# A change to a kernel

A Trainium2 kernel in raw Bass. Each change is traced through the code before it is run; then its result is given, and at the end why.

## The inputs

From the reference program:

~~~python
kernel_name = 'mk_flamingo_gated_d1_seqx_r4_f62d6f'
~~~

The reference program's inputs, by name, type and shape:

~~~text
x: float32 [16, 100, 512]
ctx_2048: float32 [16, 361, 512]
mask_BxS2_bf1: bool [16, 361]
g_xattn: float32 [1]
g_ffn: float32 [1]
L0_xattn_Wq: float32 [512, 512]
L0_xattn_Wk: float32 [512, 128]
L0_xattn_Wv: float32 [512, 128]
L0_xattn_Wo: float32 [512, 512]
L0_ffn_w_gate: float32 [2048, 512]
L0_ffn_w_up: float32 [2048, 512]
L0_ffn_w_down: float32 [512, 2048]
L0_ffn_ln_weight: float32 [2048]
~~~

## The kernel

This version passes the check below. Parts that the changes do not touch are left out, as marked.

~~~python
from contextlib import ExitStack
import concourse.bass as bass
from concourse import mybir
F32 = mybir.dt.float32
F32R = mybir.dt.float32r
BF16 = mybir.dt.bfloat16
U8 = mybir.dt.uint8
ALU = mybir.AluOpType
ACT = mybir.ActivationFunctionType
AX_X = mybir.AxisListType.X
P = 128
B, SQ, D = 16, 100, 512
SK = 361
SKP = SK + 1
G, HPG, DH = 4, 4, 32
H = G * HPG
HQ = HPG * SQ
C = D // P
F = 2048
FC = F // P
NJ = F // 512
T = B * SQ
NT, TAIL = T // P, T % P
KT = 121
KT_AT = [0, 120, 240]
KT_USED = [120, 120, 121]
UNITS = len(KT_AT) * G
PAIRS = H // 2
ROWS_S = 3 * DH + 5
ROWS = ROWS_S + 2
XG = 4
WCH = 3 * C
QCH = 1024
QN = WCH * F // QCH
MASKED = float(2 ** 100)
ROUND = float(1.5 * 2 ** 23)
LN_EPS, Q_EPS, RMS_EPS = 1e-5, 1e-5, 1e-6
UNIT_AT = {3: [0, 1, 2], 4: [3, 4, 5], 5: [6, 7], 6: [8, 9], 7: [10, 11]}
PV_AT = {5: 0, 7: 1}
def flamingo_block(nc, x, ctx_t, mask, gates, wq, wk, wv, wo, w_ffn, ln_w, alibi_q, alibi_k, eye, out):
    base = (nc.sbuf_base + 31) // 32 * 32
    place = [base]
    def at(offset, name, shape, dt):
        return nc.alloc_sbuf_tensor_at(name, shape, dt, offset=offset)
    def size(shape, dt):
        n = 2 if dt == BF16 else 4
        for s in shape[1:]:
            n *= s
        return (n + 31) // 32 * 32
    def new(name, shape, dt):
        t = at(place[0], name, shape, dt)
        place[0] += size(shape, dt)
        return t
    def over(start, *specs):
        got = []
        for name, shape, dt in specs:
            got.append(at(start, name, shape, dt))
            start += size(shape, dt)
        return got, start
    ident = new("ident", [P, P], F32)
# ... lines 61 to 66 left out
    o_t = new("o_t", [P, HPG, T], F32)
    r_v = place[0]
    v_all = new("v_all", [KT, B, 3 * P], F32)
    r_c = place[0]
    ct = [new(f"ct{i}", [P, C, SKP], F32) for i in range(2)]
    cth = new("cth", [P, C, SKP], F32R)
    ctl = new("ctl", [P, C, SKP], F32R)
    khl = [new(f"khl{i}", [P, 2, SK], F32R) for i in range(2)]
    wk_f = new("wk_f", [P, C, P], F32)
    wv_f = new("wv_f", [P, C, P], F32)
    wk_h = new("wk_h", [P, C, P], F32R)
# ... lines 78 to 80 left out
    qs = [new(f"qs{i}", [ROWS, G, HQ], F32R) for i in range(3)]
    ks = [new(f"ks{i}", [ROWS, G, SKP], F32R) for i in range(3)]
    v_slot = [new(f"v_slot{i}", [KT, 3 * P], F32) for i in range(3)]
    r_p = place[0]
    p_t = new("p_t", [KT, UNITS, HQ], F32)
# ... lines 86 to 101 left out
    assert e <= r_c + 4 * size([P, C, SKP], F32)
    (mask_u, mask_r), e = over(e, ("mask_u", [B, SK], U8), ("mask_r", [B, SK], F32R))
    assert e <= r_c + 4 * size([P, C, SKP], F32)
    nm_h = new("nm_h", [H, SQ], F32R)
    nm_l = new("nm_l", [H, SQ], F32R)
    row_max = new("row_max", [SQ, H], F32)
    inv_sum = new("inv_sum", [P, HQ], F32)
    assert place[0] <= nc.sbuf_usable_end
    end_all = place[0]
    (wo_f, wo_h, wo_l, lnw, oh, ol), e = over(
        r_v, ("wo_f", [P, HPG, D], F32), ("wo_h", [P, HPG, D], F32R), ("wo_l", [P, HPG, D], F32R),
# ... lines 113 to 123 left out
    def cols(n):
        used[0] += n
        assert used[0] <= small.shape[1]
        return small[:, used[0] - n:used[0]]
# ... lines 128 to 140 left out
    f_dq = [cols(1), cols(1)]
    w_half_g, w_gu, w_dg = cols(1), cols(1), cols(1)
    q_scratch = nc.dram_tensor("q_scratch", [B, 2, P, HQ], F32, kind="Internal").ap()
    k_scratch = nc.dram_tensor("k_scratch", [B, 2, P, SK], F32, kind="Internal").ap()
    m_scratch = nc.dram_tensor("m_scratch", [B, SK], F32, kind="Internal").ap()
    x_rows = x.rearrange("b q d -> (b q) d")
    out_rows = out.rearrange("b q d -> (b q) d")
    ctx = ExitStack()
    with ctx:
        def psum(name, shape):
            return ctx.enter_context(nc.psum_tensor(name, shape, F32))
        def sem(name):
            return ctx.enter_context(nc.semaphore(name))
        bank = [psum(f"bank{i}", [P, 512]) for i in range(4)]
        wide = [psum(f"wide{i}", [P, 2, 512]) for i in range(2)]
# ... lines 156 to 185 left out
        kh_ready, kl_ready = sem("kh_ready"), sem("kl_ready")
        k_stored = [sem(f"k_stored{i}") for i in range(2)]
        qk_in = [sem(f"qk_in{i}") for i in range(3)]
        s_done, s_maxed = sem("s_done"), sem("s_maxed")
        max_turned, nmh_ready, nml_ready, nm_in = sem("max_turned"), sem("nmh_ready"), sem("nml_ready"), sem("nm_in")
        st_done, exp_done = sem("st_done"), sem("exp_done")
        pv_done, inv_ready, o_ready = sem("pv_done"), sem("inv_ready"), sem("o_ready")
        lnw_in = sem("lnw_in")
        xb_in = [sem(f"xb_in{i}") for i in range(2)]
        oh_ready, ol_ready, wo_done = sem("oh_ready"), sem("ol_ready"), sem("wo_done")
# ... lines 196 to 206 left out
        def pairs_loop(eng, first, count, step):
            with eng.Fori(0, count // 2) as i:
                for j in range(2):
                    step(i * 2 + (first + j), (first + j) % 2, i + (first + j) // 2)
        def triples_loop(eng, first, count, step):
            with eng.Fori(0, count // 3) as i:
                for j in range(3):
                    step(i * 3 + (first + j), (first + j) % 3, i + (first + j) // 3)
        block = ctx.enter_context(nc.Block())
        @block.sync
        def _(sp):
# ... lines 218 to 220 left out
            def load_x(s, par, turn):
                if not (isinstance(s, int) and s < 2):
                    sp.wait_ge(xt_done, (s - 1) * C)
                sp.dma_start(xt[par][:, :, :], x[bass.ds(s * XG, XG)].rearrange("b q d -> q b d")).then_inc(x_in[par], 16)
            def load_abs(n, par, turn):
                if not (isinstance(n, int) and n < 2):
                    sp.wait_ge(abs_done, n - 1)
                sp.dma_start(abs_in[par][:, :], w_ffn[bass.ds(n, 1)].rearrange("o p f -> p (o f)")).then_inc(abs_loaded[par], 16)
# ... lines 229 to 252 left out
            def load_ct(b, par):
                if not (isinstance(b, int) and b < 2):
                    sp.wait_ge(v_done, b - 1)
                    sp.wait_ge(ctl_ready, b - 1)
                sp.dma_start(ct[par][:, :, 0:SK], ctx_t[bass.ds(b, 1)].rearrange("o (c p) s -> p (o c) s", p=P)).then_inc(ct_in[par], 16)
# ... lines 258 to 261 left out
            def store_k(b, par):
                sp.wait_ge(kh_ready, b + 1)
                sp.wait_ge(kl_ready, b + 1)
                sp.dma_start(k_scratch[bass.ds(b, 1)].rearrange("o t p n -> p (o t) n"), khl[par][:, :, :].bitcast(F32)).then_inc(k_stored[par], 16)
            def ctx_step(b, par, turn):
                load_ct(b + 2, par)
                store_k(b, par)
            pairs_loop(sp, 0, B - 2, ctx_step)
            for b in (B - 2, B - 1):
                store_k(b, b % 2)
            def load_qk(b, slot):
                for part, t in enumerate((0, 1, 0)):
                    sp.dma_start(qs[slot][32 * part:32 * part + 32, :, :].bitcast(F32),
                                 q_scratch[bass.ds(b, 1), t].rearrange("o (g d) n -> d (o g) n", d=DH)).then_inc(qk_in[slot], 16)
                for part, t in enumerate((0, 0, 1)):
                    sp.dma_start(ks[slot][32 * part:32 * part + 32, :, 0:SK].bitcast(F32),
                                 k_scratch[bass.ds(b, 1), t].rearrange("o (g d) n -> d (o g) n", d=DH)).then_inc(qk_in[slot], 16)
                sp.dma_start(ks[slot][100:101, :, 0:SK].bitcast(F32),
                             m_scratch[bass.ds(b, 1)].rearrange("(o g) n -> o g n", g=1).broadcast_to([1, G, SK])).then_inc(qk_in[slot], 16)
                sp.dma_start(v_slot[slot][:, :], v_all[:, bass.ds(b, 1), :].rearrange("p o n -> p (o n)")).then_inc(qk_in[slot], 16)
            sp.wait_ge(q_stored, 16 * B)
            for i in range(2):
                sp.wait_ge(k_stored[i], 16 * (B // 2))
            sp.wait_ge(alibi_set, 6)
            sp.wait_ge(v_ready, B)
            load_qk(0, 0)
            load_qk(1, 1)
            def store_max(b, slot):
                sp.wait_ge(nml_ready, b + 1)
                for r, part in ((ROWS_S, nm_h), (ROWS_S + 1, nm_l)):
                    sp.dma_start(qs[slot][r:r + 1, :, :].bitcast(F32).rearrange("p g (h q) -> p (g h) q", h=HPG),
                                 part[:, :].bitcast(F32)).then_inc(nm_in, 16)
            def attention_step(b, slot, turn):
                store_max(b, slot)
                if not (isinstance(b, int) and b + 2 >= B):
                    if not (isinstance(b, int) and b == 0):
                        sp.wait_ge(pv_done, b * 3)
                    load_qk(b + 2, (slot + 2) % 3)
            attention_step(0, 0, 0)
            triples_loop(sp, 1, 12, attention_step)
            for b in range(13, B):
                attention_step(b, b % 3, b // 3)
            sp.wait_ge(o_ready, B)
            sp.dma_start(wo_f[:, :, :], wo).then_inc(wo_in, 16)
            sp.dma_start(lnw[:, :], ln_w.rearrange("(a n) -> a n", a=1).broadcast_to([P, F])).then_inc(lnw_in, 16)
            def load_xb(t, par, rows=P):
                if not (isinstance(t, int) and t < 2):
                    sp.wait_ge(x1_ready, t - 1)
                sp.dma_start(xb[par][0:rows, :], x_rows[bass.ds(t * P, rows)]).then_inc(xb_in[par], 16)
            load_xb(0, 0)
            load_xb(1, 1)
            def store_out(t, par, rows=P):
                sp.wait_ge(out_ready, t + 1)
                sp.dma_start(out_rows[bass.ds(t * P, rows)], ob[par][0:rows, :]).then_inc(out_stored[par], 16)
            def ffn_step(t, par, turn):
                load_xb(t + 2, par)
                store_out(t, par)
# ... lines 319 to 327 left out
            def passed():
                pool.sem_inc(pool_passed, 1)
            def x_rstd(s, par, turn):
                pool.wait_ge(mv_done, (s + 1) * XG)
                passed()
                nc.gpsimd.tensor_scalar(var_eps[par][0:SQ, :], mv[par][0:SQ, 1:2 * XG:2], LN_EPS, None, ALU.add).then_inc(var_set, 1)
                pool.wait_ge(var_set, s + 1)
                nc.gpsimd.tensor_tensor(rstd[par][0:SQ, :], var_eps[par][0:SQ, :],
                                        minus_half[0:SQ, :].broadcast_to([SQ, XG]), ALU.pow).then_inc(rstd_set, 1)
# ... lines 337 to 355 left out
                def load_quant(par, turn):
                    nc.gpsimd.dma_start(quant_in[par][:, :], w_ffn[bass.ds(turn, 1), :, par * QCH:(par + 1) * QCH]
                                        .rearrange("o p f -> p (o f)")).then_inc(quant_loaded[par], 16)
# ... lines 359 to 367 left out
            def ln_rstd(t, rows=P):
                pool.wait_ge(ln_step, t * 2 + 2)
                passed()
                nc.gpsimd.tensor_scalar(f_ve[0:rows], f_mv[0:rows, 1:2], LN_EPS, None, ALU.add).then_inc(f_rstd_set, 1)
                pool.wait_ge(f_rstd_set, t * 2 + 1)
                nc.gpsimd.tensor_tensor(f_rstd[0:rows], f_ve[0:rows], minus_half[0:rows], ALU.pow).then_inc(f_rstd_set, 1)
            def o_low(t, rows=P):
                pool.wait_ge(oh_ready, t + 1)
                nc.gpsimd.tensor_tensor(ol[:, :, 0:rows], o_t[:, :, bass.ds(t * P, rows)], oh[:, :, 0:rows].bitcast(F32),
                                        ALU.subtract).then_inc(ol_ready, 1)
            def round_xn(t, rows=P):
                pool.wait_ge(scales_ready, t + 1)
                if not (isinstance(t, int) and t == 0):
                    pool.wait_ge(xq_turned, t)
                passed()
                nc.gpsimd.tensor_scalar(xq_f[0:rows, :], xn[0:rows, :], f_s[0:rows], 127.0, ALU.mult, ALU.min).then_inc(xq_step, 1)
                pool.wait_ge(xq_step, t + 1)
                passed()
                nc.gpsimd.tensor_scalar(xq_f[0:rows, :], xq_f[0:rows, :], -128.0, ROUND, ALU.max, ALU.add).then_inc(xq_rounded, 1)
            def weigh(t, rows=P):
                for j in range(NJ):
                    pool.wait_ge(h_done, t * NJ + (j + 1))
                    if j == 0 and not (isinstance(t, int) and t == 0):
                        pool.wait_ge(y_step, t)
                    c = slice(512 * j, 512 * j + 512)
                    nc.gpsimd.tensor_tensor(z[0:rows, c], h2[0:rows, c], lnw[0:rows, c], ALU.mult).then_inc(z_done, 1)
            def rms(t, rows=P):
                pool.wait_ge(rms_var_set, t + 1)
                nc.gpsimd.tensor_tensor(f_r[0:rows], f_var[0:rows], minus_half[0:rows], ALU.pow).then_inc(rms_set, 1)
            def keep_x1(t, par, turn, rows=P):
                pool.wait_ge(x1_ready, t + 1)
                if not (isinstance(t, int) and t < 2):
                    pool.wait_ge(out_stored[par], turn * 16)
                passed()
                nc.gpsimd.tensor_copy(ob[par][0:rows, :], x1[par][0:rows, :]).then_inc(x1_kept, 1)
            def ffn_step(t, par, turn, ahead=P):
                if ahead:
                    o_low(t + 1, ahead)
                    ln_rstd(t + 1, ahead)
                    round_xn(t + 1, ahead)
                rows = P if ahead else TAIL
                weigh(t, rows)
                rms(t, rows)
                keep_x1(t, par, turn, rows)
# ... lines 412 to 420 left out
        def _(act):
            def copy_high(dst, src, scale=1.0):
                return nc.scalar.activation(dst, src, ACT.Identity, scale=scale)
# ... lines 424 to 428 left out
            def x_step(s, par, turn):
# ... lines 430 to 439 left out
                for h in range(HPG):
# ... lines 441 to 443 left out
                    copy_high(qhl[:, :, 0, h * SQ:(h + 1) * SQ], bank4[h][:, 0:HQ].rearrange("p (b q) -> p b q", b=XG),
                              scale=float(DH) ** -0.5).then_inc(qh_ready, 1)
            for s in range(B // XG):
                x_step(s, s % 2, s // 2)
            def ctx_step(b, par, turn):
                act.wait_ge(ct_in[par], turn * 16 + 16)
                if not (isinstance(b, int) and b == 0):
                    act.wait_ge(k_done, b)
                copy_high(cth[:, :, :], ct[par][:, :, :]).then_inc(cth_ready, 1)
                act.wait_ge(v_done, b + 1)
                copy_high(v_all[:, bass.ds(b, 1), :].rearrange("p o n -> p (o n)"), bank[2 + par][0:KT, 0:3 * P]).then_inc(v_ready, 1)
                act.wait_ge(k_done, b + 1)
                if not (isinstance(b, int) and b < 2):
                    act.wait_ge(k_stored[par], turn * 16)
                copy_high(khl[par][:, 0, :], bank[par][:, 0:SK]).then_inc(kh_ready, 1)
            act.wait_ge(pads_set, 1)
            ctx_step(0, 0, 0)
            ctx_step(1, 1, 0)
            pairs_loop(act, 2, B - 2, ctx_step)
            def exps(b, first=False):
                for j in range(UNITS):
                    act.wait_ge(st_done, b * UNITS + (j + 1))
                    if j % G == 0 and not first:
                        act.wait_ge(pv_done, b * 3 - (2 - j // G))
                    nc.scalar.activation(p_t[:, j, :], bank[j % 2][0:KT, 0:HQ], ACT.Exp).then_inc(exp_done, 1)
            def negate_max(b, first=False):
                act.wait_ge(max_turned, b + 1)
                if not first:
                    act.wait_ge(nm_in, b * 32)
                copy_high(nm_h[:, :], wide[1][0:H, 0, 0:SQ], scale=-1.0).then_inc(nmh_ready, 1)
            negate_max(0, first=True)
            exps(0, first=True)
            negate_max(1)
            def attention_step(b, slot, turn):
                exps(b - 1)
                negate_max(b)
            with act.Fori(2, B) as b:
                attention_step(b, 0, 0)
            exps(B - 1)
            def o_high(t, rows=P):
                if isinstance(t, int) and t == 0:
                    act.wait_ge(o_ready, B)
                else:
                    act.wait_ge(wo_done, t)
                copy_high(oh[:, :, 0:rows], o_t[:, :, bass.ds(t * P, rows)]).then_inc(oh_ready, 1)
            def xq_out(t, rows=P):
                act.wait_ge(xq_turned, t + 1)
                nc.scalar.activation(xq[:, :, 0:rows], bank[2][:, :].rearrange("p (c n) -> p c n", c=C)[:, :, 0:rows],
                                     ACT.Identity, bias=minus_round).then_inc(xq_ready, 1)
# ... lines 493 to 503 left out
            def square(t, j, rows):
                act.wait_ge(h_done, t * NJ + (j + 1))
                if not (isinstance(t, int) and t == 0 and j == 0):
                    act.wait_ge(sq_done, t * NJ + j)
                if j == 0 and not (isinstance(t, int) and t == 0):
                    act.wait_ge(rms_var_set, t)
                nc.scalar.activation(sq_junk[0:rows, :], h2[0:rows, 512 * j:512 * j + 512], ACT.Square,
                                     accum_out=f_ssq[0:rows, j:j + 1]).then_inc(sq_done, 1)
            def yq_out(t, rows=P):
                for n in range(FC // 4):
                    act.wait_ge(y_turned, t * 4 + (n + 1))
                    if n == 0 and not (isinstance(t, int) and t == 0):
                        act.wait_ge(down_done, t)
                    nc.scalar.activation(yq[:, 4 * n:4 * n + 4, 0:rows],
                                         bank[2 + (n + 1) % 2][:, :].rearrange("p (c n) -> p c n", c=4)[:, :, 0:rows],
                                         ACT.Identity, bias=minus_round).then_inc(yq_ready, 1)
# ... lines 520 to 523 left out
            def ffn_step(t, par, turn, ahead=P, last=True):
                rows = P if ahead else TAIL
                if ahead:
                    o_high(t + 1, ahead)
                silu(t, par, rows)
                if ahead:
                    xq_out(t + 1, ahead)
                if last:
                    yq_out(t - 1)
# ... lines 533 to 538 left out
        def _(dve):
# ... lines 540 to 587 left out
            dve.wait_ge(w_total, 1)
            nc.vector.tensor_scalar(w_mean, bank4[0][:, 0:3], 1.0 / (D * F), Q_EPS, ALU.mult, ALU.max).then_inc(wstat, 1)
            dve.wait_ge(wstat, 2)
            nc.vector.reciprocal(w_scale, w_mean).then_inc(w_scale_set, 1)
            nc.vector.tensor_scalar(w_half_g, w_mean[:, 0:1], 0.5, None, ALU.mult).then_inc(wstat, 1)
            dve.wait_ge(wstat, 3)
            nc.vector.tensor_tensor(w_gu, w_half_g, w_mean[:, 1:2], ALU.mult).then_inc(wstat, 1)
            dve.wait_ge(gate_done, 1)
            nc.vector.tensor_scalar(w_dg, w_mean[:, 2:3], gate_t[:, 1:2], 1.0 / 127.0, ALU.mult, ALU.mult).then_inc(wstat, 1)
            def ctx_step(b, par, turn):
                dve.wait_ge(cth_ready, b + 1)
                nc.vector.tensor_tensor(ctl[:, :, :], ct[par][:, :, :], cth[:, :, :].bitcast(F32), ALU.subtract).then_inc(ctl_ready, 1)
                dve.wait_ge(kh_ready, b + 1)
                nc.vector.tensor_tensor(khl[par][:, 1, :], bank[par][:, 0:SK], khl[par][:, 0, :].bitcast(F32), ALU.subtract).then_inc(kl_ready, 1)
            pairs_loop(dve, 0, B, ctx_step)
            def maxima(b):
                for u in range(PAIRS):
                    dve.wait_ge(s_done, b * PAIRS + (u + 1))
                    nc.vector.tensor_reduce(row_max[:, 2 * u:2 * u + 2], wide[u % 2][0:SQ, :, 0:SK], AX_X, ALU.max).then_inc(s_maxed, 1)
            def negate_low(b):
                dve.wait_ge(nmh_ready, b + 1)
                nc.vector.scalar_tensor_tensor(out=nm_l[:, :], in0=wide[1][0:H, 0, 0:SQ], scalar=-1.0,
                                               in1=nm_h[:, :].bitcast(F32), op0=ALU.mult, op1=ALU.subtract).then_inc(nml_ready, 1)
            def normalise(b, first=False):
                dve.wait_ge(pv_done, b * 3 + 3)
                if not first:
                    dve.wait_ge(o_ready, b)
                nc.vector.reciprocal(inv_sum[:, :], bank[3][:, 0:HQ]).then_inc(inv_ready, 1)
                dve.wait_ge(inv_ready, b + 1)
                nc.vector.tensor_tensor(o_t[:, :, bass.ds(b * SQ, SQ)], bank[2][:, 0:HQ].rearrange("p (h q) -> p h q", h=HPG),
                                        inv_sum[:, :].rearrange("p (h q) -> p h q", h=HPG), ALU.mult).then_inc(o_ready, 1)
            maxima(0)
            negate_low(0)
            maxima(1)
            negate_low(1)
            normalise(0, first=True)
            def attention_step(b, slot, turn):
                maxima(b)
                negate_low(b)
                normalise(b - 1)
            with dve.Fori(2, B) as b:
                attention_step(b, 0, 0)
            normalise(B - 1)
            dve.wait_ge(wo_high, 1)
            nc.vector.tensor_tensor(wo_l[:, :, :], wo_f[:, :, :], wo_h[:, :, :].bitcast(F32), ALU.subtract).then_inc(wo_low, 1)
            def first_sublayer(t, par, turn, rows=P):
                r = slice(0, rows)
# ... lines 635 to 638 left out
                nc.vector.scalar_tensor_tensor(out=x1[par][r, :], in0=bank[0][r, :], scalar=gate_t[r, 0:1], in1=xb[par][r, :],
                                               op0=ALU.mult, op1=ALU.add).then_inc(x1_ready, 1)
                dve.wait_ge(x1_ready, t + 1)
                nc.vector.bn_stats(f_bn[r], x1[par][r, :]).then_inc(ln_step, 1)
# ... lines 643 to 679 left out
            def largest(t, j, r):
                dve.wait_ge(z_done, t * NJ + (j + 1))
                nc.vector.tensor_reduce(f_zmax[r, j:j + 1], z[r, 512 * j:512 * j + 512], AX_X, ALU.max,
                                        apply_absolute_value=True).then_inc(zmax_done, 1)
# ... lines 684 to 710 left out
            def second_sublayer(t, par, turn, rows=P):
                r = slice(0, rows)
                dve.wait_ge(down_done, t + 1)
                dve.wait_ge(x1_kept, t + 1)
                nc.vector.scalar_tensor_tensor(out=ob[par][r, :], in0=bank[1][r, :], scalar=f_dq[par][r], in1=ob[par][r, :],
                                               op0=ALU.mult, op1=ALU.add).then_inc(out_ready, 1)
# ... lines 717 to 720 left out
            def ffn_step(t, par, turn, ahead=P):
                rows = P if ahead else TAIL
                if ahead:
                    first_sublayer(t + 1, 1 - par, (t + 1) // 2 if isinstance(t, int) else turn + par, ahead)
                swiglu(t, par, rows)
                quantise_h(t, par, rows)
                second_sublayer(t - 1, 1 - par, (t - 1) // 2 if isinstance(t, int) else turn + par - 1)
# ... lines 728 to 732 left out
        def _(pe):
            def three_pass(dst, pairs):
                last = len(pairs) * 3 - 1
                n = 0
                for (ah, al), (bh, bl) in pairs:
                    for a, b in ((ah, bh), (al, bh), (ah, bl)):
                        mm = nc.tensor.matmul(dst, a, b, start=(n == 0), stop=(n == last))
                        n += 1
                return mm
# ... lines 742 to 762 left out
            def ctx_step(b, par, turn):
                pe.wait_ge(ct_in[par], turn * 16 + 16)
                if not (isinstance(b, int) and b < 2):
                    pe.wait_ge(v_ready, b - 1)
                for kt, k0 in enumerate(KT_AT):
                    for c in range(C):
                        mm = nc.tensor.matmul(bank[2 + par][0:KT, kt * P:(kt + 1) * P], ct[par][:, c, k0:k0 + KT],
                                              wv_f[:, c, :], start=(c == 0), stop=(c == C - 1))
                mm.then_inc(v_done, 1)
                pe.wait_ge(ctl_ready, b + 1)
                if not (isinstance(b, int) and b < 2):
                    pe.wait_ge(kl_ready, b - 1)
                three_pass(bank[par][:, 0:SKP], [((wk_h[:, c, :], wk_l[:, c, :]), (cth[:, c, :], ctl[:, c, :]))
                                                 for c in range(C)]).then_inc(k_done, 1)
# ... lines 777 to 781 left out
            pe.wait_ge(v_ready, B)
            pe.wait_ge(kl_ready, B)
            pe.wait_ge(w_scale_set, 1)
            def scores(b, slot, turn, u, first):
                if u == 0:
                    pe.wait_ge(qk_in[slot], turn * 128 + 128)
                if not (first and u < 2):
                    pe.wait_ge(s_maxed, b * PAIRS + (u - 1))
                if u == 1 and not first:
                    pe.wait_ge(nml_ready, b)
                for k in range(2):
                    g, h = divmod(2 * u + k, HPG)
                    mm = nc.tensor.matmul(wide[u % 2][0:SQ, k, 0:SKP], qs[slot][0:ROWS_S, g, h * SQ:(h + 1) * SQ],
                                          ks[slot][0:ROWS_S, g, :], start=True, stop=True)
                mm.then_inc(s_done, 1)
            def scores_t(b, slot, j, first):
                kt, g = divmod(j, G)
                if j == 0:
                    pe.wait_ge(nm_in, b * 32 + 32)
                if not (first and j < 2):
                    pe.wait_ge(exp_done, b * UNITS + (j - 1))
                nc.tensor.matmul(bank[j % 2][0:KT, 0:HQ], ks[slot][:, g, KT_AT[kt]:KT_AT[kt] + KT], qs[slot][:, g, :],
                                 start=True, stop=True).then_inc(st_done, 1)
            def weighted_values(b, slot, kt, first):
                n = KT_USED[kt]
                pe.wait_ge(exp_done, b * UNITS + G * (kt + 1))
                if kt == 0 and not first:
                    pe.wait_ge(o_ready, b)
                for g in range(G):
                    nc.tensor.matmul(bank[2][32 * g:32 * g + 32, 0:HQ],
                                     v_slot[slot][0:n, kt * P + DH * g:kt * P + DH * (g + 1)],
                                     p_t[0:n, kt * G + g, :], start=(kt == 0), stop=(kt == 2), tile_position=(0, 32 * g))
                for g in range(G):
                    mm = nc.tensor.matmul(bank[3][32 * g:32 * g + 32, 0:HQ], ones_keys[0:n, :], p_t[0:n, kt * G + g, :],
                                          start=(kt == 0), stop=(kt == 2), tile_position=(0, 32 * g))
                mm.then_inc(pv_done, 1)
            def turn_maxima(b):
                pe.wait_ge(s_maxed, b * PAIRS + PAIRS)
                nc.tensor.transpose(wide[1][0:H, 0, 0:SQ], row_max[:, :], ident[0:SQ, 0:SQ]).then_inc(max_turned, 1)
            def attention_step(b, slot, turn, first=False):
                before = (slot + 2) % 3
                for u in range(PAIRS):
                    scores(b, slot, turn, u, False)
                    for j in UNIT_AT.get(u, []):
                        scores_t(b - 1, before, j, first)
                    if u in PV_AT:
                        weighted_values(b - 1, before, PV_AT[u], first)
                weighted_values(b - 1, before, 2, first)
                turn_maxima(b)
            for u in range(PAIRS):
                scores(0, 0, 0, u, True)
            turn_maxima(0)
            attention_step(1, 1, 0, first=True)
            attention_step(2, 2, 0)
            triples_loop(pe, 3, 12, attention_step)
            attention_step(15, 0, 5)
            for j in range(UNITS):
                scores_t(B - 1, (B - 1) % 3, j, False)
                if j % G == G - 1 and j > G:
                    weighted_values(B - 1, (B - 1) % 3, j // G - 1, False)
            weighted_values(B - 1, (B - 1) % 3, 2, False)
            def attention_out(t, rows=P):
                pe.wait_ge(ol_ready, t + 1)
                if isinstance(t, int) and t == 0:
                    pe.wait_ge(wo_low, 1)
                else:
                    pe.wait_ge(x1_ready, t)
                three_pass(bank[0][0:rows, :], [((oh[:, h, 0:rows], ol[:, h, 0:rows]), (wo_h[:, h, :], wo_l[:, h, :]))
                                                for h in range(HPG)]).then_inc(wo_done, 1)
            def turn_xq(t, rows=P):
                pe.wait_ge(xq_rounded, t + 1)
                if not (isinstance(t, int) and t < 3):
                    pe.wait_ge(yq_ready, (t - 2) * 4)
                for c in range(C):
                    mm = nc.tensor.transpose(bank[2][:, c * P:c * P + rows], xq_f[0:rows, c * P:(c + 1) * P], ident[0:rows, 0:rows])
                mm.then_inc(xq_turned, 1)
            def gate_up(t, rows=P):
                pe.wait_ge(xq_ready, t + 1)
                for j in range(NJ):
                    if not (isinstance(t, int) and t == 0 and j < 2):
                        pe.wait_ge(h_done, t * NJ + (j - 1))
                    for m in range(2):
                        for c in range(C):
                            mm = nc.tensor.matmul(wide[j % 2][0:rows, m, :], xq[:, c, 0:rows],
                                                  w_q[:, m * C + c, 512 * j:512 * j + 512], start=(c == 0), stop=(c == C - 1))
                    mm.then_inc(gu_done, 1)
# ... lines 868 to 878 left out
            def down(t, rows=P):
                if not (isinstance(t, int) and t == 0):
                    pe.wait_ge(out_ready, t)
                for k in range(FC):
                    if k % 4 == 0:
                        pe.wait_ge(yq_ready, t * 4 + (k // 4 + 1))
                    mm = nc.tensor.matmul(bank[1][0:rows, :], yq[:, k, 0:rows], w_q[:, 2 * C + k // 4, (k % 4) * D:(k % 4 + 1) * D],
                                          start=(k == 0), stop=(k == FC - 1))
                mm.then_inc(down_done, 1)
            def ffn_step(t, par, turn, ahead=P, last=True):
                rows = P if ahead else TAIL
                if ahead:
                    attention_out(t + 1, ahead)
                gate_up(t, rows)
                if ahead:
                    turn_xq(t + 1, ahead)
                if last:
                    turn_y(t - 1)
                    down(t - 1)
# ... lines 898 to 908 left out
    def high(a):
        return (a.view(np.uint32) & np.uint32(0xFFFFF000)).view(np.float32)
# ... lines 911 to 918 left out
    return rows_q.reshape(5, G, HQ), rows_k.reshape(7, G, SKP), np.eye(P, dtype=np.float32)
def kernel(x, ctx_2048, mask_BxS2_bf1, g_xattn, g_ffn, L0_xattn_Wq, L0_xattn_Wk, L0_xattn_Wv, L0_xattn_Wo,
# ... lines 921 to 924 left out
    nc = bacc.Bacc("TRN2", target_bir_lowering=False, num_devices=1)
    def by_chunk(w):
        return np.asarray(w).reshape(-1, P, w.shape[-1]).transpose(1, 0, 2)
    wq = by_chunk(L0_xattn_Wq).reshape(P, C, G, HPG, DH).transpose(0, 1, 3, 2, 4).reshape(P, C, D)
    wo = np.asarray(L0_xattn_Wo).reshape(G, HPG, DH, D).transpose(0, 2, 1, 3).reshape(P, HPG, D)
    gate_up = [np.asarray(w).T.reshape(C, P, F) for w in (L0_ffn_w_gate, L0_ffn_w_up)]
    down = np.asarray(L0_ffn_w_down).T.reshape(C, C, P, D).transpose(0, 2, 1, 3).reshape(C, P, F)
    alibi_q, alibi_k, eye = _constants()
    given = {
        "x": np.asarray(x),
        "ctx_t": np.asarray(ctx_2048).transpose(0, 2, 1),
        "mask": np.asarray(mask_BxS2_bf1).view(np.uint8),
        "gates": np.concatenate([np.asarray(g_xattn), np.asarray(g_ffn)]),
        "wq": wq, "wk": by_chunk(L0_xattn_Wk), "wv": by_chunk(L0_xattn_Wv), "wo": wo,
        "w_ffn": np.concatenate([*gate_up, down]),
        "ln_w": np.asarray(L0_ffn_ln_weight),
        "alibi_q": alibi_q, "alibi_k": alibi_k, "eye": eye,
    }
    given = {name: np.ascontiguousarray(a) for name, a in given.items()}
    args = {name: nc.dram_tensor(name, a.shape, mybir.dt.from_np(a.dtype), kind="ExternalInput").ap()
            for name, a in given.items()}
    out = nc.dram_tensor("out", (B, SQ, D), F32, kind="ExternalOutput").ap()
# ... lines 947 to 950 left out
~~~

## The check

Each version is built for the chip and then run in the instruction-level simulator with its race detector on. The run must end, and the outputs must be finite and agree with the reference within bounds. A version can fail by a data race, a semaphore race, a deadlock, NaN or inf, wrong values, a read of memory that it has not written, or a refusal by the build. The simulator fills memory that was never written with NaN and refuses most reads of bytes that still belong to an earlier tile. The race detector takes semaphore waits and drains, with what follows from them, as order. Queue order serves between TensorE's matmuls and transposes, except in the row-tile case below; on another engine it does not order a compute instruction's write after an earlier compute instruction's read, whatever the distance. It also counts as data races, when nothing orders them, two engines on one PSUM bank and 32-partition quadrant, reads included; two matmuls from different row tiles of one tiling mode into one bank and quadrant; and two Pool instructions in which different Q7 cores both read or both write the same 16 partitions, the cores being counted from each operand's start partition. A wait on an engine's compute instruction covers its earlier compute instructions. Most reads of SBUF or PSUM bytes last written under another tensor's name are refused, padding included.

## Change 1, to the kernel above

~~~diff
--- before.py
+++ after.py
@@ -35,8 +35,11 @@
 MASKED = float(2 ** 100)
 ROUND = float(1.5 * 2 ** 23)
 LN_EPS, Q_EPS, RMS_EPS = 1e-5, 1e-5, 1e-6
-UNIT_AT = {3: [0, 1, 2], 4: [3, 4, 5], 5: [6, 7], 6: [8, 9], 7: [10, 11]}
-PV_AT = {5: 0, 7: 1}
+OLD_PAIRS = 3
+NORMALISE_AT = 4
+BEHIND = {0: [("s", 1)], 1: [("v", 2)], 2: [("s", 2)],
+          3: [("t", 0), ("t", 1), ("t", 2)], 4: [("t", 3), ("t", 4), ("t", 5)], 5: [("t", 6), ("t", 7), ("t", 8)],
+          6: [("v", 0), ("t", 9), ("t", 10)], 7: [("t", 11), ("s", 0), ("v", 1)]}
 def flamingo_block(nc, x, ctx_t, mask, gates, wq, wk, wv, wo, w_ffn, ln_w, alibi_q, alibi_k, eye, out):
     base = (nc.sbuf_base + 31) // 32 * 32
     place = [base]
@@ -71,7 +74,7 @@
     ct = [new(f"ct{i}", [P, C, SKP], F32) for i in range(2)]
     cth = new("cth", [P, C, SKP], F32R)
     ctl = new("ctl", [P, C, SKP], F32R)
-    khl = [new(f"khl{i}", [P, 2, SK], F32R) for i in range(2)]
+    khl = [new(f"khl{i}", [P, 2, SKP], F32R) for i in range(2)]
     wk_f = new("wk_f", [P, C, P], F32)
     wv_f = new("wv_f", [P, C, P], F32)
     wk_h = new("wk_h", [P, C, P], F32R)
@@ -102,10 +105,11 @@
     assert e <= r_c + 4 * size([P, C, SKP], F32)
     (mask_u, mask_r), e = over(e, ("mask_u", [B, SK], U8), ("mask_r", [B, SK], F32R))
     assert e <= r_c + 4 * size([P, C, SKP], F32)
-    nm_h = new("nm_h", [H, SQ], F32R)
-    nm_l = new("nm_l", [H, SQ], F32R)
+    nm_q = new("nm_q", [SQ, 2 * H], F32R)
+    nm_t = new("nm_t", [2 * H, SQ], F32R)
     row_max = new("row_max", [SQ, H], F32)
     inv_sum = new("inv_sum", [P, HQ], F32)
+    log_sum = new("log_sum", [P, HQ], F32)
     assert place[0] <= nc.sbuf_usable_end
     end_all = place[0]
     (wo_f, wo_h, wo_l, lnw, oh, ol), e = over(
@@ -141,7 +145,7 @@
     f_dq = [cols(1), cols(1)]
     w_half_g, w_gu, w_dg = cols(1), cols(1), cols(1)
     q_scratch = nc.dram_tensor("q_scratch", [B, 2, P, HQ], F32, kind="Internal").ap()
-    k_scratch = nc.dram_tensor("k_scratch", [B, 2, P, SK], F32, kind="Internal").ap()
+    k_scratch = nc.dram_tensor("k_scratch", [B, 2, P, SKP], F32, kind="Internal").ap()
     m_scratch = nc.dram_tensor("m_scratch", [B, SK], F32, kind="Internal").ap()
     x_rows = x.rearrange("b q d -> (b q) d")
     out_rows = out.rearrange("b q d -> (b q) d")
@@ -186,10 +190,12 @@
         kh_ready, kl_ready = sem("kh_ready"), sem("kl_ready")
         k_stored = [sem(f"k_stored{i}") for i in range(2)]
         qk_in = [sem(f"qk_in{i}") for i in range(3)]
+        v_in = [sem(f"v_in{i}") for i in range(3)]
         s_done, s_maxed = sem("s_done"), sem("s_maxed")
-        max_turned, nmh_ready, nml_ready, nm_in = sem("max_turned"), sem("nmh_ready"), sem("nml_ready"), sem("nm_in")
+        nm_split, nm_turned, nm_ready, nm_in = sem("nm_split"), sem("nm_turned"), sem("nm_ready"), sem("nm_in")
         st_done, exp_done = sem("st_done"), sem("exp_done")
-        pv_done, inv_ready, o_ready = sem("pv_done"), sem("inv_ready"), sem("o_ready")
+        pv_value, pv_done, o_ready = sem("pv_value"), sem("pv_done"), sem("o_ready")
+        log_ready, inv_ready, newton_step = sem("log_ready"), sem("inv_ready"), sem("newton_step")
         lnw_in = sem("lnw_in")
         xb_in = [sem(f"xb_in{i}") for i in range(2)]
         oh_ready, ol_ready, wo_done = sem("oh_ready"), sem("ol_ready"), sem("wo_done")
@@ -270,36 +276,40 @@
             for b in (B - 2, B - 1):
                 store_k(b, b % 2)
             def load_qk(b, slot):
-                for part, t in enumerate((0, 1, 0)):
-                    sp.dma_start(qs[slot][32 * part:32 * part + 32, :, :].bitcast(F32),
-                                 q_scratch[bass.ds(b, 1), t].rearrange("o (g d) n -> d (o g) n", d=DH)).then_inc(qk_in[slot], 16)
-                for part, t in enumerate((0, 0, 1)):
-                    sp.dma_start(ks[slot][32 * part:32 * part + 32, :, 0:SK].bitcast(F32),
-                                 k_scratch[bass.ds(b, 1), t].rearrange("o (g d) n -> d (o g) n", d=DH)).then_inc(qk_in[slot], 16)
+                q, k, n = q_scratch[bass.ds(b, 1)], k_scratch[bass.ds(b, 1)], "o t (d g) n -> (o t d) g n"
+                for rows, src in ((qs[slot][0:2 * DH], q), (qs[slot][2 * DH:3 * DH], q[:, 0:1])):
+                    sp.dma_start(rows.bitcast(F32), src.rearrange(n, g=G)).then_inc(qk_in[slot], 16)
+                for rows, src in ((ks[slot][0:DH], k[:, 0:1]), (ks[slot][DH:3 * DH], k)):
+                    sp.dma_start(rows.bitcast(F32), src.rearrange(n, g=G)).then_inc(qk_in[slot], 16)
                 sp.dma_start(ks[slot][100:101, :, 0:SK].bitcast(F32),
                              m_scratch[bass.ds(b, 1)].rearrange("(o g) n -> o g n", g=1).broadcast_to([1, G, SK])).then_inc(qk_in[slot], 16)
-                sp.dma_start(v_slot[slot][:, :], v_all[:, bass.ds(b, 1), :].rearrange("p o n -> p (o n)")).then_inc(qk_in[slot], 16)
+            def load_v(b, slot):
+                sp.dma_start(v_slot[slot][:, :], v_all[:, bass.ds(b, 1), :].rearrange("p o n -> p (o n)")).then_inc(v_in[slot], 16)
             sp.wait_ge(q_stored, 16 * B)
             for i in range(2):
                 sp.wait_ge(k_stored[i], 16 * (B // 2))
             sp.wait_ge(alibi_set, 6)
             sp.wait_ge(v_ready, B)
-            load_qk(0, 0)
-            load_qk(1, 1)
+            for b in range(2):
+                load_qk(b, b)
+                load_v(b, b)
             def store_max(b, slot):
-                sp.wait_ge(nml_ready, b + 1)
-                for r, part in ((ROWS_S, nm_h), (ROWS_S + 1, nm_l)):
-                    sp.dma_start(qs[slot][r:r + 1, :, :].bitcast(F32).rearrange("p g (h q) -> p (g h) q", h=HPG),
-                                 part[:, :].bitcast(F32)).then_inc(nm_in, 16)
+                sp.wait_ge(nm_ready, b + 1)
+                for part in range(2):
+                    sp.dma_start(qs[slot][ROWS_S + part:ROWS_S + part + 1, :, :].bitcast(F32).rearrange("p g (h q) -> p (g h) q", h=HPG),
+                                 nm_t[H * part:H * part + H, :].bitcast(F32)).then_inc(nm_in, 16)
             def attention_step(b, slot, turn):
-                store_max(b, slot)
-                if not (isinstance(b, int) and b + 2 >= B):
-                    if not (isinstance(b, int) and b == 0):
-                        sp.wait_ge(pv_done, b * 3)
-                    load_qk(b + 2, (slot + 2) % 3)
-            attention_step(0, 0, 0)
-            triples_loop(sp, 1, 12, attention_step)
-            for b in range(13, B):
+                store_max(b - 1, (slot + 2) % 3)
+                if not (isinstance(b, int) and b + 1 >= B):
+                    if not (isinstance(b, int) and b == 1):
+                        sp.wait_ge(st_done, (b - 1) * UNITS)
+                    load_qk(b + 1, (slot + 1) % 3)
+                    if not (isinstance(b, int) and b == 1):
+                        sp.wait_ge(pv_done, (b - 1) * 3)
+                    load_v(b + 1, (slot + 1) % 3)
+            attention_step(1, 1, 0)
+            triples_loop(sp, 2, 12, attention_step)
+            for b in range(14, B + 1):
                 attention_step(b, b % 3, b // 3)
             sp.wait_ge(o_ready, B)
             sp.dma_start(wo_f[:, :, :], wo).then_inc(wo_in, 16)
@@ -455,7 +465,7 @@
                 act.wait_ge(k_done, b + 1)
                 if not (isinstance(b, int) and b < 2):
                     act.wait_ge(k_stored[par], turn * 16)
-                copy_high(khl[par][:, 0, :], bank[par][:, 0:SK]).then_inc(kh_ready, 1)
+                copy_high(khl[par][:, 0, :], bank[par][:, 0:SKP]).then_inc(kh_ready, 1)
             act.wait_ge(pads_set, 1)
             ctx_step(0, 0, 0)
             ctx_step(1, 1, 0)
@@ -466,20 +476,29 @@
                     if j % G == 0 and not first:
                         act.wait_ge(pv_done, b * 3 - (2 - j // G))
                     nc.scalar.activation(p_t[:, j, :], bank[j % 2][0:KT, 0:HQ], ACT.Exp).then_inc(exp_done, 1)
-            def negate_max(b, first=False):
-                act.wait_ge(max_turned, b + 1)
+            def turned_max(b, first=False):
+                act.wait_ge(nm_turned, b + 1)
                 if not first:
                     act.wait_ge(nm_in, b * 32)
-                copy_high(nm_h[:, :], wide[1][0:H, 0, 0:SQ], scale=-1.0).then_inc(nmh_ready, 1)
-            negate_max(0, first=True)
+                copy_high(nm_t[:, :], wide[1][0:2 * H, 0, 400:400 + SQ]).then_inc(nm_ready, 1)
+            def inverse_sums(b):
+                act.wait_ge(pv_done, b * 3 + 3)
+                if not (isinstance(b, int) and b == 0):
+                    act.wait_ge(o_ready, b)
+                nc.scalar.activation(log_sum[:, :], bank[3][:, 0:HQ], ACT.Ln).then_inc(log_ready, 1)
+                act.wait_ge(log_ready, b + 1)
+                nc.scalar.activation(inv_sum[:, :], log_sum[:, :], ACT.Exp, scale=-1.0).then_inc(inv_ready, 1)
+            nc.scalar.preload_act_table_set("natural_log_exp_and_others")
+            turned_max(0, first=True)
             exps(0, first=True)
-            negate_max(1)
-            def attention_step(b, slot, turn):
+            def attention_step(b):
+                turned_max(b - 1)
+                inverse_sums(b - 2)
                 exps(b - 1)
-                negate_max(b)
             with act.Fori(2, B) as b:
-                attention_step(b, 0, 0)
-            exps(B - 1)
+                attention_step(b)
+            attention_step(B)
+            inverse_sums(B - 1)
             def o_high(t, rows=P):
                 if isinstance(t, int) and t == 0:
                     act.wait_ge(o_ready, B)
@@ -598,35 +617,42 @@
                 dve.wait_ge(cth_ready, b + 1)
                 nc.vector.tensor_tensor(ctl[:, :, :], ct[par][:, :, :], cth[:, :, :].bitcast(F32), ALU.subtract).then_inc(ctl_ready, 1)
                 dve.wait_ge(kh_ready, b + 1)
-                nc.vector.tensor_tensor(khl[par][:, 1, :], bank[par][:, 0:SK], khl[par][:, 0, :].bitcast(F32), ALU.subtract).then_inc(kl_ready, 1)
+                nc.vector.tensor_tensor(khl[par][:, 1, :], bank[par][:, 0:SKP], khl[par][:, 0, :].bitcast(F32), ALU.subtract).then_inc(kl_ready, 1)
             pairs_loop(dve, 0, B, ctx_step)
-            def maxima(b):
-                for u in range(PAIRS):
+            def maxima(b, pairs):
+                for u in pairs:
                     dve.wait_ge(s_done, b * PAIRS + (u + 1))
                     nc.vector.tensor_reduce(row_max[:, 2 * u:2 * u + 2], wide[u % 2][0:SQ, :, 0:SK], AX_X, ALU.max).then_inc(s_maxed, 1)
-            def negate_low(b):
-                dve.wait_ge(nmh_ready, b + 1)
-                nc.vector.scalar_tensor_tensor(out=nm_l[:, :], in0=wide[1][0:H, 0, 0:SQ], scalar=-1.0,
-                                               in1=nm_h[:, :].bitcast(F32), op0=ALU.mult, op1=ALU.subtract).then_inc(nml_ready, 1)
-            def normalise(b, first=False):
-                dve.wait_ge(pv_done, b * 3 + 3)
+            def split_max(b, first=False):
+                dve.wait_ge(s_maxed, b * PAIRS + PAIRS)
                 if not first:
-                    dve.wait_ge(o_ready, b)
-                nc.vector.reciprocal(inv_sum[:, :], bank[3][:, 0:HQ]).then_inc(inv_ready, 1)
+                    dve.wait_ge(nm_turned, b)
+                nc.vector.tensor_scalar(nm_q[:, 0:H], row_max[:, :], -1.0, None, ALU.mult).then_inc(nm_split, 1)
+                dve.wait_ge(nm_split, b * 2 + 1)
+                nc.vector.scalar_tensor_tensor(out=nm_q[:, H:2 * H], in0=row_max[:, :], scalar=-1.0,
+                                               in1=nm_q[:, 0:H].bitcast(F32), op0=ALU.mult, op1=ALU.subtract).then_inc(nm_split, 1)
+            def normalise(b):
                 dve.wait_ge(inv_ready, b + 1)
-                nc.vector.tensor_tensor(o_t[:, :, bass.ds(b * SQ, SQ)], bank[2][:, 0:HQ].rearrange("p (h q) -> p h q", h=HPG),
-                                        inv_sum[:, :].rearrange("p (h q) -> p h q", h=HPG), ALU.mult).then_inc(o_ready, 1)
-            maxima(0)
-            negate_low(0)
-            maxima(1)
-            negate_low(1)
-            normalise(0, first=True)
-            def attention_step(b, slot, turn):
-                maxima(b)
-                negate_low(b)
-                normalise(b - 1)
+                nc.vector.tensor_tensor(log_sum[:, :], bank[3][:, 0:HQ], inv_sum[:, :], ALU.mult).then_inc(newton_step, 1)
+                dve.wait_ge(newton_step, b * 2 + 1)
+                nc.vector.scalar_tensor_tensor(out=log_sum[:, :], in0=log_sum[:, :], scalar=2.0, in1=inv_sum[:, :],
+                                               op0=ALU.subtract, op1=ALU.mult).then_inc(newton_step, 1)
+                dve.wait_ge(newton_step, b * 2 + 2)
+                nc.vector.scalar_tensor_tensor(out=o_t[:, :, bass.ds(b * SQ, SQ)], in0=bank[2][:, 0:HQ].rearrange("p (h q) -> p h q", h=HPG),
+                                               scalar=-1.0, in1=log_sum[:, :].rearrange("p (h q) -> p h q", h=HPG),
+                                               op0=ALU.mult, op1=ALU.mult).then_inc(o_ready, 1)
+            maxima(0, range(PAIRS))
+            split_max(0, first=True)
+            maxima(1, range(PAIRS))
+            split_max(1)
+            def attention_step(b):
+                maxima(b, range(NORMALISE_AT))
+                normalise(b - 2)
+                maxima(b, range(NORMALISE_AT, PAIRS))
+                split_max(b)
             with dve.Fori(2, B) as b:
-                attention_step(b, 0, 0)
+                attention_step(b)
+            normalise(B - 2)
             normalise(B - 1)
             dve.wait_ge(wo_high, 1)
             nc.vector.tensor_tensor(wo_l[:, :, :], wo_f[:, :, :], wo_h[:, :, :].bitcast(F32), ALU.subtract).then_inc(wo_low, 1)
@@ -784,11 +810,9 @@
             pe.wait_ge(w_scale_set, 1)
             def scores(b, slot, turn, u, first):
                 if u == 0:
-                    pe.wait_ge(qk_in[slot], turn * 128 + 128)
+                    pe.wait_ge(qk_in[slot], turn * 80 + 80)
                 if not (first and u < 2):
                     pe.wait_ge(s_maxed, b * PAIRS + (u - 1))
-                if u == 1 and not first:
-                    pe.wait_ge(nml_ready, b)
                 for k in range(2):
                     g, h = divmod(2 * u + k, HPG)
                     mm = nc.tensor.matmul(wide[u % 2][0:SQ, k, 0:SKP], qs[slot][0:ROWS_S, g, h * SQ:(h + 1) * SQ],
@@ -802,44 +826,55 @@
                     pe.wait_ge(exp_done, b * UNITS + (j - 1))
                 nc.tensor.matmul(bank[j % 2][0:KT, 0:HQ], ks[slot][:, g, KT_AT[kt]:KT_AT[kt] + KT], qs[slot][:, g, :],
                                  start=True, stop=True).then_inc(st_done, 1)
-            def weighted_values(b, slot, kt, first):
+            def values(b, slot, kt, turn, first):
                 n = KT_USED[kt]
                 pe.wait_ge(exp_done, b * UNITS + G * (kt + 1))
-                if kt == 0 and not first:
-                    pe.wait_ge(o_ready, b)
+                if kt == 0:
+                    pe.wait_ge(v_in[slot], turn * 16 + 16)
+                    if not first:
+                        pe.wait_ge(o_ready, b)
                 for g in range(G):
-                    nc.tensor.matmul(bank[2][32 * g:32 * g + 32, 0:HQ],
-                                     v_slot[slot][0:n, kt * P + DH * g:kt * P + DH * (g + 1)],
-                                     p_t[0:n, kt * G + g, :], start=(kt == 0), stop=(kt == 2), tile_position=(0, 32 * g))
+                    mm = nc.tensor.matmul(bank[2][32 * g:32 * g + 32, 0:HQ],
+                                          v_slot[slot][0:n, kt * P + DH * g:kt * P + DH * (g + 1)],
+                                          p_t[0:n, kt * G + g, :], start=(kt == 0), stop=(kt == 2), tile_position=(0, 32 * g))
+                mm.then_inc(pv_value, 1)
+            def sums(b, kt):
+                n = KT_USED[kt]
                 for g in range(G):
                     mm = nc.tensor.matmul(bank[3][32 * g:32 * g + 32, 0:HQ], ones_keys[0:n, :], p_t[0:n, kt * G + g, :],
                                           start=(kt == 0), stop=(kt == 2), tile_position=(0, 32 * g))
                 mm.then_inc(pv_done, 1)
-            def turn_maxima(b):
-                pe.wait_ge(s_maxed, b * PAIRS + PAIRS)
-                nc.tensor.transpose(wide[1][0:H, 0, 0:SQ], row_max[:, :], ident[0:SQ, 0:SQ]).then_inc(max_turned, 1)
-            def attention_step(b, slot, turn, first=False):
-                before = (slot + 2) % 3
+            def turn_maxima(b, first=False):
+                pe.wait_ge(nm_split, b * 2 + 2)
+                if not first:
+                    pe.wait_ge(nm_ready, b)
+                nc.tensor.transpose(wide[1][0:2 * H, 0, 400:400 + SQ], nm_q[:, :].bitcast(F32), ident[0:SQ, 0:SQ]).then_inc(nm_turned, 1)
+            def behind(b, slot, turn, u):
+                old = 2 if u < OLD_PAIRS else 1
+                if isinstance(b, int) and not 0 <= b - old < B:
+                    return
+                first = isinstance(b, int) and b == old
+                slot_before = (slot - old) % 3
+                turn_before = turn - (1 if slot < old else 0)
+                for kind, n in BEHIND[u]:
+                    if kind == "t":
+                        scores_t(b - old, slot_before, n, first)
+                    elif kind == "v":
+                        values(b - old, slot_before, n, turn_before, first)
+                    else:
+                        sums(b - old, n)
+            def attention_step(b, slot, turn):
                 for u in range(PAIRS):
-                    scores(b, slot, turn, u, False)
-                    for j in UNIT_AT.get(u, []):
-                        scores_t(b - 1, before, j, first)
-                    if u in PV_AT:
-                        weighted_values(b - 1, before, PV_AT[u], first)
-                weighted_values(b - 1, before, 2, first)
-                turn_maxima(b)
-            for u in range(PAIRS):
-                scores(0, 0, 0, u, True)
-            turn_maxima(0)
-            attention_step(1, 1, 0, first=True)
-            attention_step(2, 2, 0)
+                    scores(b, slot, turn, u, isinstance(b, int) and b == 0)
+                    behind(b, slot, turn, u)
+                turn_maxima(b, isinstance(b, int) and b == 0)
+            for b in range(3):
+                attention_step(b, b, 0)
             triples_loop(pe, 3, 12, attention_step)
             attention_step(15, 0, 5)
-            for j in range(UNITS):
-                scores_t(B - 1, (B - 1) % 3, j, False)
-                if j % G == G - 1 and j > G:
-                    weighted_values(B - 1, (B - 1) % 3, j // G - 1, False)
-            weighted_values(B - 1, (B - 1) % 3, 2, False)
+            for b in (B, B + 1):
+                for u in range(PAIRS if b == B else OLD_PAIRS):
+                    behind(b, b % 3, b // 3, u)
             def attention_out(t, rows=P):
                 pe.wait_ge(ol_ready, t + 1)
                 if isinstance(t, int) and t == 0:
@@ -925,7 +960,7 @@
     nc = bacc.Bacc("TRN2", target_bir_lowering=False, num_devices=1)
     def by_chunk(w):
         return np.asarray(w).reshape(-1, P, w.shape[-1]).transpose(1, 0, 2)
-    wq = by_chunk(L0_xattn_Wq).reshape(P, C, G, HPG, DH).transpose(0, 1, 3, 2, 4).reshape(P, C, D)
+    wq = by_chunk(L0_xattn_Wq).reshape(P, C, G, HPG, DH).transpose(0, 1, 3, 4, 2).reshape(P, C, D)
     wo = np.asarray(L0_xattn_Wo).reshape(G, HPG, DH, D).transpose(0, 2, 1, 3).reshape(P, HPG, D)
     gate_up = [np.asarray(w).T.reshape(C, P, F) for w in (L0_ffn_w_gate, L0_ffn_w_up)]
     down = np.asarray(L0_ffn_w_down).T.reshape(C, C, P, D).transpose(0, 2, 1, 3).reshape(C, P, F)
@@ -935,7 +970,7 @@
         "ctx_t": np.asarray(ctx_2048).transpose(0, 2, 1),
         "mask": np.asarray(mask_BxS2_bf1).view(np.uint8),
         "gates": np.concatenate([np.asarray(g_xattn), np.asarray(g_ffn)]),
-        "wq": wq, "wk": by_chunk(L0_xattn_Wk), "wv": by_chunk(L0_xattn_Wv), "wo": wo,
+        "wq": wq, "wk": by_chunk(L0_xattn_Wk).reshape(P, C, G, DH).transpose(0, 1, 3, 2).reshape(P, C, P), "wv": by_chunk(L0_xattn_Wv), "wo": wo,
         "w_ffn": np.concatenate([*gate_up, down]),
         "ln_w": np.asarray(L0_ffn_ln_weight),
         "alibi_q": alibi_q, "alibi_k": alibi_k, "eye": eye,
~~~

### Trace

1. The diff in order.
 - Constants: UNIT_AT/PV_AT become OLD_PAIRS, NORMALISE_AT, BEHIND.
 - khl and k_scratch widen from SK=361 to SKP=362.
 - nm_h, nm_l become nm_q [100,32] and nm_t [32,100]; log_sum is added.
 - Semaphores: v_in, nm_split, nm_turned, nm_ready, pv_value, log_ready, newton_step.
 - Sync: load_qk has five DMAs, load_v is split off, and the steps shift.
 - Act: turned_max, inverse_sums, a table preload.
 - DVE: split_max, and normalise by a Newton step.
 - PE: values, sums, turn_maxima, behind.
 - Host: wq and wk columns are reordered to (d g).

2. Widths. store_k moves khl [128,2,362] into k_scratch[b] as p,(o t),n with n=362, which matches. Column 361 comes from bank[par][:,0:362], which three_pass writes at 0:SKP. Its source column in ct is the pad, guarded by pads_set, and the old code already multiplied it. ks is now loaded over [0:32,:,0:362] with k's 362 columns. Can the rows 0..95 pad column conflict with an initial pad write to ks? Any such write precedes alibi_set>=6 or lines left out; the DMA follows that wait. Column 361 of K is finite if the pad is zero.

3. Row layout. Columns are now d*4+g, so scratch partition p=d*4+g, and "(d g)" yields row d. The view "(o t d) g n" needs o, t, d to merge: with t stride 128*n and d stride 4*n, 32*4*n=128*n, so t and d merge. For o of size 1, that is harmless. qs[0:64] receives t=0 (high) then t=1 (low); 64:96 gets high. ks 0:32 high; 32:96 is k: high at 32:64, low at 64:96. Products: qh·kh + ql·kh + qh·kl, as before. The head part h is selected by a slice of wq; with D ordered (hpg,d,g), chunk h of 128 columns still holds head-part h. Output column h*100+q is unchanged. V stays (g d), used at DH*g, consistent with wo.

4. Semaphore counts. load_qk makes 2+2+1=5 increments of 16, 80 per use; scores waits turn*80+80. v_in waits turn*16+16. Two uses of one slot's semaphore: load_qk(3) is issued after scores_t of batch 0 is done, st_done 12, which follows scores of batch 0 that waited on 80. Ordered. The v_in slot 0 second increment follows pv_done 3, after values(0,0) waited on 16.

5. Sync steps. Step b=1: store_max(0,0), load_qk(2,2), load_v(2,2). Step b=2, slot 2: store_max(1,1), wait st_done>=12, load_qk(3,0), wait pv_done>=3, load_v(3,0). triples_loop(sp,2,12) covers 2..13 with slots 2,0,1; then 14,15,16; step 16 only does store_max(15, slot (1+2)%3=0), and 15%3=0. Is qs[0]'s old content still read when load_qk(3,0) lands? Its readers are scores(0) and scores_t(0); st_done 12 covers both. Rows 96..100 are untouched by load; rows 101,102 are rewritten by store_max(3). ROWS_S=101, so the rows agree.

6. PE deadlock test. PE batch 1: u=0 scores(1,0) waits s_maxed >= 7; u=0's "s" at old 2 gives b=-1, skipped. At u=3, scores_t(0,0) waits nm_in>=32. That needs nm_ready 1, which needs nm_turned 1, by turn_maxima(0) after nm_split 2. All precede. PE turn: batch 2, u=0 behind gives sums(0,1), u=1 values(0,2), u=2 sums(0,2), giving pv_done 3. sums(0,0) ran in batch 1 at u=7. Order of values: 0 at u6, 1 at u7, 2 next.
 Exp: values(0,0) waits exp_done>=4; scores_t 0..8 run by u5, exps frees each. scores_t j waits exp_done j-1. Act exps(0) for j%4==0, first: no wait.

7. Batch 2 in PE, u=3: scores_t(1,0) waits exp_done >= 11, and nm_in>=64. Act after exps(0): attention_step(2): turned_max(1) needs nm_turned 2 (turn_maxima(1) at end of batch 1) and nm_in>=32. Then inverse_sums(0) waits pv_done 3, supplied at batch 2 u=2. Then exps(1). PE at u=3 waits on nm_in 64, from store_max(1) in sync step 2, after step 1's loads. No cycle.
 DVE batch 2: maxima 0..3, normalise(0), maxima 4..7. PE's u=5 scores needs s_maxed 2*8+4, maxima 0..3; u=6 needs s_maxed +5, after normalise(0), which needs inv_ready 1, already reached after u=2. PE u=6 values(1,0) waits o_ready 1: normalise(0). exps(1) j=0 waits pv_done>=3-2=1, met. Later exps(b) j=4 waits b*3-1, j=8 b*3. All by u=2.
 values(1,0) waits exp_done 16, which needs st_done 16, issued. Good.

8. p_t reuse: exps(1) overwrites p_t group kt after pv_done; pv_done increments after sums, and matmuls complete in order, so values (0,kt) earlier are covered: values(0,2) at u1 precedes sums(0,2) at u2. Values(0,1) at u7 precedes sums(0,1).

9. PSUM bank 3: sums(1,0) in batch 2 u=7 begins bank 3 for batch 1. It has no explicit o_ready wait, but values(1,0) at u=6 waited o_ready>=1 on the same queue, after normalise(0)'s reads of bank 3 and log reads. Bank 3 Act versus DVE: DVE reads after inv_ready; Act reads after pv_done and o_ready b. Act's Ln for b overwrites log_sum after o_ready b, DVE finished with it. inv_sum likewise.

10. wide[1] bank, columns 400:500 of half 0, is a new sharing. Does turn_maxima(b) conflict with maxima(b,7) on DVE? nm_split 2b+2 follows s_maxed 8b+8 waited by DVE. Act's read in turned_max(b) of wide[1][0:32,0,400:500]: what orders it against scores(b+1,1), which writes wide[1] half 0, partitions 0..99? The removed wait was nml_ready at u==1. scores(b+1,1) waits s_maxed >= (b+1)*8, already met by maxima(b,7). Nothing waits on nm_ready there. For b=0: Act turned_max(0) waits nm_turned 1 then reads bank wide[1] half 0, quadrant 0. PE after turn_maxima(0) issues scores(1,0), waiting s_maxed 7 and qk_in[1] 80, then scores(1,1) with s_maxed 8, met. No wait follows from nm_ready 1.

11. Could another wait close it? In attention step 1, behind at u=0 is skipped for b=1. At u=0 in batch 2, sums(0,1) waits nothing. For batch 3, u=1 values(1,2) waits exp_done 24, after scores(3,1), and Act's turned_max(2) precedes inverse_sums(1), after exps(1). So nothing before scores(3,1) involves turned_max(2). s_maxed comes from DVE; split_max waits nm_turned, not nm_ready. qk_in[1] for batch 1 has no such dependence. For b=3, load_qk(3) follows store_max(1), nm_ready 2, but the needed value is 3 for turned_max(2).

12. Do bytes and bank sharing matter? PE writes columns 0:362, Act reads 400:500: disjoint bytes but the same 2 KiB bank, [128,2,512] fp32 giving one bank per half. The Trainium skill's PSUM page states that two engines on one bank and quadrant at once collide, disjoint columns included; partitions 0..31 are shared. The detector counts this. DVE maxima(b+1,1) also reads that bank after s_done, unordered with Act's read.

13. Other legality: transpose of nm_q bitcast F32 yields 32x100 in PSUM; Act writes nm_t as F32R. Reading the -max split in high and low survives if rounding is lossless; DVE wrote nm_q as F32R. Newton: sum*inv-2, times inv, then times -1: correct sign. bank[3] and inv_sum: one PSUM input. The final op takes bank[2] only. All legal.

14. Weighing: slots, counts, layouts and Newton close. The dropped nml_ready wait leaves turned_max's read on Act unordered with scores(b+1,1) on PE in wide[1] half 0, quadrant 0, and it arises at batch 0 already. The forecast is a data race, a PSUM bank conflict, met in the first batches.

Verdict before the run: it fails with a data race (chance of passing: 6 in 100).

### Result

The version failed with a data race.

~~~text
PsumBankConflict: PSUM bank conflict (core 0): Activation READ(wide1) and the earlier PE WRITE(wide1) both use PSUM bank 6, partitions 0-31, and nothing orders them: the earlier instruction is PE instruction #661 and engine Activation is only synchronized with PE instructions through #658.
Prior Instruction I-2797 :  PE Matmult wait:S[s_maxed]>=8 out=[dt.float32@wide1_set:[[1024, 100], [1, 362]]] in=[dt.float32r@ks1_72_set:[[1448, 101], [1, 362]], dt.float32r@qs1_69_set+200:[[1600, 101], [1, 100]]] start_tensor_calc=True stop_tensor_calc=True tile_size=(128, 128) tile_position=(0, 0) 
Current Instruction I-1099 : ACT Activation wait:S[nm_turned]>=1 out=[dt.float32r@nm_t_93_set:[[100, 32], [1, 100]]] in=[dt.float32@wide1_set+400:[[1024, 32], [1, 100]], 0, 1, 0] func=ActivationFunctionType.Identity  update:S[nm_ready]++1
~~~

## Trying a fix

Step 10 found it: PE #661, waiting `s_maxed` >= 8, is the first matmul of `scores(1, 1)`; the Activation read of `wide1` +400 is `turned_max(0)`, ordered only through #658, likely `turn_maxima(0)`. The deleted wait needs its `nm_ready` counterpart.

~~~diff
--- before.py
+++ after.py
@@ -814,4 +814,6 @@
                 if not (first and u < 2):
                     pe.wait_ge(s_maxed, b * PAIRS + (u - 1))
+                if u == 1 and not first:
+                    pe.wait_ge(nm_ready, b)
                 for k in range(2):
                     g, h = divmod(2 * u + k, HPG)
~~~

Waiting for `nm_ready` >= b puts every `scores(b, 1)` after `turned_max(b - 1)`, and DVE's later reads follow through `s_done`. Activation reaches that copy after `exps(b - 2)`, whose PE inputs were issued in batch b - 1, so no cycle arises. Banks 2 and 3 stay ordered by `o_ready`. The remaining risk lies in later code hidden by this stop: left-out overlays and the accuracy of the logarithm with its Newton step. Chance of passing: 85 in 100.

The patched version passed the check.

The run confirms the `nm_ready` wait: the patched version passed the whole check, though it was not run on a chip. The patch cures the fault: the overlap that it removes is the one that the bank rule forbids. The `nm_ready` wait inside `turn_maxima` now repeats an order already held in its batch and could go, which was not run. The forecast's worry about left-out overlays and accuracy did not come true in the simulator.

## Why change 1 failed

The bank rule decides: two engines on one PSUM bank and 32-partition quadrant need order, disjoint columns or not, by the check and by the skill's PSUM page. Before the change, the `nml_ready` wait held the matmul until DVE had read the turned maxima, itself after Activation. On hardware an overlap raises an error, and colliding reads mostly return wrong data, here the negated maxima (not run).

The trace in hindsight. The forecast was right. Steps 10, 11 and 12 decided it: the order lost with the old wait, the lack of a substitute, and the shared bank and quadrant.

Step 10 calls the use of the `wide[1]` bank a new sharing, which is not so: the version before already turned its maxima into `wide[1][0:H, 0, 0:SQ]`, in the same bank, and only the columns 400 to 499 and the partitions 16 to 31 of the same quadrant are new.

Step 12's second pair, DVE's `maxima` read of that bank against Activation's copy, is ordered in the patched version: its `scores` at `u == 1` waits for `nm_ready`, and DVE follows through `s_done`.

Step 2's pad column rests partly on left-out lines. That doubt, the slot and semaphore counts, and the Newton step are settled for the simulator by the patched version.

To carry over. When a rewrite removes a wait along with the semaphore it renames, list which accesses to the shared PSUM bank that wait kept apart, and find what orders them now. Moving the data to other columns of the same bank and quadrant does not replace it.
